# Graph-attention layer followed by a top-2 mixture-of-experts feed-forward layer

A Trainium2 kernel in raw Bass, and a series of changes to it. Each change is traced through the code, then its result is given.

The kernel keeps the batch in SBUF and works on pairs of batch items, `NP` pairs in all. The first loop normalizes `x`, gathers node features per edge and computes attention scores; the second weights and sums the edge values, adds them into `x_sb`, normalizes the sum into `u` and transposes it; the third runs the chosen experts. Each compute engine runs its own copy of a loop, mostly through `turns`, where turn `i` handles several pairs at different lags, and many loop buffers and PSUM banks have two slots chosen by the pair's parity. Semaphores, most of them raised once per pair, order the engines, and some slots are protected through the order of work inside a turn, with explicit extra waits in the last turns. Matrix work runs on `tensor`, many PSUM reads and the table functions on `scalar`, most elementwise work and the statistics on `vector`, and the reciprocal square roots on `gpsimd`.

## The inputs

The reference program's inputs, by name, type and shape:

~~~text
x: float32 [32, 256, 128]
adj: float32 [256, 256]
L0_gnn_W_lin: float32 [128, 128]
L0_gnn_W_val: float32 [128, 128]
L0_gnn_a: float32 [4, 32]
L0_gnn_W_out: float32 [128, 128]
L0_gnn_src: int32 [256]
L0_gnn_dst: int32 [256]
L0_ffn_Wr: float32 [128, 8]
L0_ffn_br: float32 [8]
L0_ffn_W1: float32 [8, 128, 256]
L0_ffn_b1: float32 [8, 256]
L0_ffn_W2: float32 [8, 256, 128]
L0_ffn_b2: float32 [8, 128]
L0_ffn_gamma: float32 [128]
L0_ffn_beta: float32 [128]
~~~

## The kernel

This version passes the check below. Parts that the changes do not touch are left out, as marked.

~~~python
import concourse.bass as bass
from concourse import mybir
from contextlib import ExitStack
def gnn_moe_program(nc, x, adj, nets, a_col, router, w1, w2, edges_row, edges_col, br, biases, gamma, beta, out):
    f32 = mybir.dt.float32
    f32r = mybir.dt.float32r
    i32 = mybir.dt.int32
    u32 = mybir.dt.uint32
    ALU = mybir.AluOpType
    ACT = mybir.ActivationFunctionType
    AX = mybir.AxisListType
    ACTIVATION, VECTOR = mybir.EngineType.Activation, mybir.EngineType.DVE
    P = 128
    B, N, D = x.shape
    C = N // P
    E = edges_row.shape[1]
    K = E // P
    H = 4
    DH = D // H
    X = br.shape[0]
    F = w1.shape[1] // X
    FC = F // P
    EW = F
    assert EW == FC * D
    TOP = 2
    ROWS = B * H
    G = 2
    NP = B // G
    T = G * C
    CAPACITY = float(-(-B * N * 5 // 4 // X))
    SLOPE = 0.2
    LN_EPS = 1e-5
    LOG_EPS = 1e-8
    LOW = -1e30
    ctx = ExitStack()
    with ctx:
        def sb(name, shape, dt=f32):
            return ctx.enter_context(nc.sbuf_tensor(name, shape, dt))
        def sem(name):
            return ctx.enter_context(nc.semaphore(name))
        x_sb = sb("x_sb", [P, B * N // P * D])
        v_sb = sb("v_sb", [P, B * K * D])
        uT_sb = v_sb
# ... lines 44 to 48 left out
        router_sb = sb("router_sb", [P, X])
        br_sb = sb("br_sb", [B, X])
        biases_sb = sb("biases_sb", [X, F + D])
        adj_sb = sb("adj_sb", [P, C * N])
        a_sb = sb("a_sb", [P, 1])
        a_heads = sb("a_heads", [P, H])
        ident = sb("ident", [P, P])
        ones = sb("ones", [P, P])
        minus_half = sb("minus_half", [P, T])
        minus_one = sb("minus_one", [P, T])
        ln_eps = sb("ln_eps", [P, T])
        log_eps = sb("log_eps", [P, 1])
        usum = sb("usum", [P, B])
        edges_row_i = sb("edges_row_i", [P, E], i32)
        edges_col_i = sb("edges_col_i", [P, 2 * K], i32)
        edges_col_f = sb("edges_col_f", [P, 2 * K])
        count_row = sb("count_row", [P, N])
        node_row = sb("node_row", [P, N])
        node_col = sb("node_col", [P, C])
# ... lines 68 to 81 left out
        adj_edge = sb("adj_edge", [P, K])
        log_adj = sb("log_adj", [P, K])
        same = sb("same", [P, E + 1])
        start_low = sb("start_low", [P, E])
        is_last = sb("is_last", [P, E])
        stats = sb("stats", [P, 2 * T * 6])
        mean_var = sb("mean_var", [P, 2 * T * 2])
        var_eps = sb("var_eps", [P, 2 * T])
        rstd = sb("rstd", [P, 2 * T])
        minus_mean = sb("minus_mean", [P, 2 * T])
        shift = sb("shift", [P, 2 * T])
        z = sb("z", [P, 2 * T * D])
        z_hi = sb("z_hi", [P, 2 * T * D], f32r)
        z_lo = sb("z_lo", [P, 2 * T * D], f32r)
        gathered = sb("gathered", [P, 2 * G * 2 * E])
        q_low = sb("q_low", [P, 2 * G * E])
        act_q = sb("act_q", [P, 2 * G * E])
        av = sb("av", [P, 2 * G * K * D])
        target_hot, adj_pick = av[:, 0:K * N], av[:, K * N:2 * K * N]
        yT = sb("yT", [P, 2 * G * N])
# ... lines 102 to 127 left out
        psum = ctx.enter_context(nc.psum_tensor("psum", [P, 8 * 512], f32))
        banks = [psum[:, n * 512:(n + 1) * 512] for n in range(8)]
        XCH = 8
        s_edges, s_nets, s_adj, s_route_in, s_w1_in, s_w2_in = (sem(n) for n in (
            "s_edges", "s_nets", "s_adj", "s_route_in", "s_w1_in", "s_w2_in"))
        s_x = [sem(f"s_x_in{n}") for n in range(XCH)]
        s_const, s_ident, s_heads, s_prep, s_prep_pe, s_sorted, s_hots, s_adj_pe, s_adj_dve, s_log = (
            sem(n) for n in ("s_const", "s_ident", "s_heads", "s_prep", "s_prep_pe", "s_sorted", "s_hots",
                             "s_adj_pe", "s_adj_dve", "s_log"))
        s_same, s_mm = sem("s_same"), sem("s_mm")
        s_stats, s_mv, s_ve, s_rstd, s_z, s_zhi, s_zlo, s_G, s_gt, s_vp, s_vs, s_lr, s_e = (
            sem(n) for n in ("s_stats", "s_mv", "s_ve", "s_rstd", "s_z", "s_zhi", "s_zlo", "s_G", "s_gt",
                             "s_vp", "s_vs", "s_lr", "s_e"))
        s_sm, s_sm_pe, s_sm_act = sem("s_sm"), sem("s_sm_pe"), sem("s_sm_act")
        s_av, s_y, s_ys, s_o, s_x1, s_shift, s_u_dve, s_u_act, s_t, s_ut = (
            sem(n) for n in ("s_av", "s_y", "s_ys", "s_o", "s_x1", "s_shift", "s_u_dve", "s_u_act", "s_t", "s_ut"))
        s_rt, s_rt_pe, s_rt_act = sem("s_rt"), sem("s_rt_pe"), sem("s_rt_act")
        s_w1_hi, s_w1_lo, s_uhi, s_ulo, s_xb = (sem(n) for n in ("s_w1_hi", "s_w1_lo", "s_uhi", "s_ulo", "s_xb"))
        s_w1, s_w2, s_h, s_gelu, s_f, s_s, s_tr, s_c, s_res, s_out = (
            sem(n) for n in ("s_w1", "s_w2", "s_h", "s_gelu", "s_f", "s_s", "s_tr", "s_c", "s_res", "s_out"))
        block = ctx.enter_context(nc.Block())
        def live(n):
            return not isinstance(n, int) or 0 <= n < NP
        def turns(eng, lag, turn, first=0):
            head = max(lag + lag % 2, 2)
            for i in range(first, head):
                turn(i, i % 2)
            with eng.Fori(head // 2, NP // 2) as j:
                turn(2 * j, 0)
                turn(2 * j + 1, 1)
            for i in range(NP, NP + lag):
                turn(i, i % 2)
        def cut(t, b, width, at=0, n=None):
            return t[:, bass.ds(b * width + at, width if n is None else n)]
        def load_offsets(engine, n):
            _, values = nc.values_load_multi_w_load_instructions(
                offsets_i[0:1, bass.ds(n * G * TOP, G * TOP)], engines=[engine], min_val=0, max_val=(X - 1) * EW,
                skip_runtime_bounds_check_because="the offsets are clamped to the table where they are computed")
            return values
        W_LIN, W_VAL, W_OUT = (nets_sb[:, n * D:(n + 1) * D] for n in range(3))
        def layer_norm_scale(pool, n, s, done):
            var = cut(mean_var, s, 2 * T).rearrange("p (t k) -> p t k", k=2)[:, :, 1]
            nc.gpsimd.tensor_tensor(cut(var_eps, s, T), var, ln_eps[:, :], ALU.add).then_inc(s_ve, 1)
            pool.wait_ge(s_ve, done + n + 1)
            nc.gpsimd.tensor_tensor(cut(rstd, s, T), cut(var_eps, s, T), minus_half[:, :],
                                    ALU.pow).then_inc(s_rstd, 1)
        def statistics(src, s):
            for t in range(T):
                last = nc.vector.bn_stats(cut(stats, s, T * 6, t * 6, 6), src[:, t * D:(t + 1) * D])
            last.then_inc(s_stats, 1)
        def means(s):
            for t in range(T):
                last = nc.vector.bn_aggr(cut(mean_var, s, T * 2, t * 2, 2), cut(stats, s, T * 6, t * 6, 6))
            last.then_inc(s_mv, 1)
        def normed(dst, src, s, slots, done):
            for t in slots:
                last = nc.vector.tensor_scalar(dst[:, t * D:(t + 1) * D], src[:, t * D:(t + 1) * D],
                                               cut(mean_var, s, 2 * T, 2 * t, 1), cut(rstd, s, T, t, 1),
                                               ALU.subtract, ALU.mult)
            last.then_inc(done, 1)
        @block.sync
        def _(sp):
            step = B // XCH
            def load_x(n):
                sp.dma_start(x_sb[:, n * step * C * D:(n + 1) * step * C * D]
                             .rearrange("p (b k) -> p b k", b=step),
                             x[n * step:(n + 1) * step].rearrange("b (p c) d -> p b (c d)", p=P)
                             ).then_inc(s_x[n], 16)
            sp.dma_start(edges_row_i[:], edges_row[0].partition_broadcast(P)).then_inc(s_edges, 16)
            sp.dma_start(edges_col_i[:], edges_col).then_inc(s_edges, 16)
            load_x(0)
            sp.dma_start(nets_sb[:], nets).then_inc(s_nets, 16)
            sp.dma_start(a_sb[:], a_col).then_inc(s_nets, 16)
            sp.dma_start(adj_sb[:].rearrange("p (c m) -> p c m", c=C),
                         adj.rearrange("(p c) m -> p c m", p=P)).then_inc(s_adj, 16)
            for n in range(1, XCH):
                load_x(n)
            sp.dma_start(router_sb[:], router).then_inc(s_route_in, 16)
            sp.dma_start(br_sb[:], br.partition_broadcast(B)).then_inc(s_route_in, 16)
            sp.dma_start(biases_sb[:], biases).then_inc(s_route_in, 16)
            sp.dma_start(gamma_sb[:], gamma.partition_broadcast(P)).then_inc(s_route_in, 16)
            sp.dma_start(beta_sb[:], beta.partition_broadcast(P)).then_inc(s_route_in, 16)
            sp.dma_start(w1_sb[:, 0:X * EW], w1).then_inc(s_w1_in, 16)
            sp.dma_start(w2_sb[:], w2).then_inc(s_w2_in, 16)
            with sp.Fori(0, NP) as n:
                sp.wait_ge(s_res, n + 1)
                sp.dma_start(out[bass.ds(n * G, G)].rearrange("b (p c) d -> p b (c d)", p=P),
                             cut(x_sb, n, T * D).rearrange("p (b k) -> p b k", b=G)).then_inc(s_out, 16)
            sp.wait_ge(s_out, 16 * NP)
        @block.gpsimd
        def _(pool):
            nc.gpsimd.iota(count_row[:], [[1, N]], base=0, channel_multiplier=0,
                           allow_small_or_imprecise_dtypes=True).then_inc(s_const, 1)
            nc.gpsimd.iota(edge_col[:], [[P, K]], base=0, channel_multiplier=1,
                           allow_small_or_imprecise_dtypes=True).then_inc(s_const, 1)
            nc.gpsimd.iota(node_col[:], [[1, C]], base=0, channel_multiplier=C,
                           allow_small_or_imprecise_dtypes=True).then_inc(s_const, 1)
            nc.gpsimd.iota(node_row[:].rearrange("p (c n) -> p c n", c=C), [[1, C], [C, P]], base=0,
                           channel_multiplier=0, allow_small_or_imprecise_dtypes=True).then_inc(s_const, 1)
            nc.gpsimd.memset(log_eps[:], LOG_EPS).then_inc(s_const, 1)
            nc.gpsimd.memset(same[:], 0.0).then_inc(s_const, 1)
            nc.gpsimd.memset(a_heads[:], 0.0).then_inc(s_const, 1)
            nc.gpsimd.memset(ones[:], 1.0).then_inc(s_const, 1)
            nc.gpsimd.memset(minus_half[:], -0.5).then_inc(s_const, 1)
            nc.gpsimd.memset(minus_one[:], -1.0).then_inc(s_const, 1)
            nc.gpsimd.memset(ln_eps[:], LN_EPS).then_inc(s_const, 1)
            nc.gpsimd.memset(ident[:], 0.0).then_inc(s_ident, 1)
            pool.wait_ge(s_ident, 1)
            nc.gpsimd.affine_select(out=ident[:], in_=ident[:], compare_op=ALU.not_equal, fill=1.0, base=0,
                                    pattern=[[-1, P]], channel_multiplier=1).then_inc(s_ident, 1)
            pool.wait_ge(s_const, 11)
            def turn(n, s):
                pool.wait_ge(s_mv, n + 1)
                layer_norm_scale(pool, n, s, 0)
            turn(0, 0)
            pool.wait_ge(s_sorted, 2)
            for c in range(C):
                nc.gpsimd.tensor_scalar(cut(source_of, c, E), cut(sorted_row, 0, E), node_col[:, c:c + 1], None,
                                        ALU.is_equal).then_inc(s_hots, 1)
            turn(1, 1)
            for k in range(K):
                nc.gpsimd.tensor_scalar(cut(target_hot, k, N), count_row[:], sorted_col[:, 2 * k + 1:2 * k + 2],
                                        None, ALU.is_equal).then_inc(s_hots, 1)
            turns(pool, 0, turn, 2)
            for k in range(K):
                nc.gpsimd.tensor_scalar(cut(spread, k, N), node_row[:], sorted_col[:, 2 * k:2 * k + 1], None,
                                        ALU.is_equal).then_inc(s_hots, 1)
            pool.wait_ge(s_same, 1)
            nc.gpsimd.tensor_scalar(start_low[:], same[:, 0:E], -LOW, LOW, ALU.mult, ALU.add).then_inc(s_hots, 1)
            nc.gpsimd.tensor_scalar(is_last[:], same[:, 1:E + 1], -1.0, 1.0, ALU.mult,
                                    ALU.add).then_inc(s_hots, 1)
            pool.wait_ge(s_w1_hi, 1)
            nc.gpsimd.tensor_tensor(w1_parts[:, X * EW:2 * X * EW], w1_sb[:, 0:X * EW],
                                    w1_parts[:, 0:X * EW].bitcast(f32), ALU.subtract).then_inc(s_w1_lo, 1)
            def turn(n, s):
                pool.wait_ge(s_mv, NP + n + 1)
                if not isinstance(n, int) or n >= 2:
                    pool.wait_ge(s_u_act, n - 1)
                    pool.wait_ge(s_u_dve, n - 1)
                mean = cut(mean_var, s, 2 * T).rearrange("p (t k) -> p t k", k=2)[:, :, 0]
                nc.gpsimd.tensor_tensor(cut(minus_mean, s, T), mean, minus_one[:, :], ALU.mult).then_inc(s_mm, 1)
                layer_norm_scale(pool, n, s, NP)
                pool.wait_ge(s_rstd, NP + n + 1)
                nc.gpsimd.tensor_tensor(cut(shift, s, T), cut(minus_mean, s, T), cut(rstd, s, T),
                                        ALU.mult).then_inc(s_shift, 1)
            turns(pool, 0, turn)
            pool.wait_ge(s_route_in, 16 * 5)
            def turn(i, r):
                if live(i):
                    pool.wait_ge(s_uhi, i + 1)
                    nc.gpsimd.tensor_tensor(cut(uT_lo, r, G * N), cut(uT_sb, i, G * N),
                                            cut(uT_hi, r, G * N).bitcast(f32), ALU.subtract).then_inc(s_ulo, 1)
                if live(i - 4):
                    pool.wait_ge(s_mv, 2 * NP + i - 4 + 1)
                    layer_norm_scale(pool, i - 4, r, 2 * NP)
                if live(i):
                    pair = cut(x_sb, i, T * D).rearrange("p (t d) -> p t d", t=T)
                    nc.gpsimd.tensor_tensor(pair, pair, beta_sb[:].unsqueeze(1).to_broadcast([P, T, D]),
                                            ALU.add).then_inc(s_xb, 1)
            turns(pool, 4, turn)
        @block.scalar
        def _(act):
            nc.scalar.preload_act_table_set("natural_log_exp_and_others")
            act.wait_ge(s_const, 11)
            act.wait_ge(s_nets, 32)
            for h in range(H):
                nc.scalar.copy(a_heads[h * DH:(h + 1) * DH, h:h + 1],
                               a_sb[h * DH:(h + 1) * DH, :]).then_inc(s_heads, 1)
            act.wait_ge(s_prep_pe, 2)
            act.wait_ge(s_prep, PREP_GATHER)
            nc.scalar.copy(sorted_row[:], banks[6]).then_inc(s_sorted, 1)
            nc.scalar.copy(sorted_col[:], banks[7][:, 0:2 * K]).then_inc(s_sorted, 1)
            def turn(i, r):
                if live(i - 2):
                    n, s = i - 2, r
                    act.wait_ge(s_z, n + 1)
                    nc.scalar.copy(cut(z_hi, s, T * D), cut(z, s, T * D)).then_inc(s_zhi, 1)
                if live(i - 3):
                    n, s = i - 3, (r + 1) % 2
                    act.wait_ge(s_G, n + 1)
                    nc.scalar.copy(cut(gathered, s, G * 2 * E), psum[:, 2 * s * 512:(2 * s + G) * 512]
                                   ).then_inc(s_gt, 1)
                if live(i - 4):
                    n, s = i - 4, r
                    act.wait_ge(s_vp, n + 1)
                    nc.scalar.mul(cut(q_low, s, G * E), banks[4 + s], SLOPE)
                    nc.scalar.copy(cut(v_sb, n, G * K * D), banks[6]).then_inc(s_vs, 1)
            turns(act, 4, turn)
            act.wait_ge(s_adj_dve, 2)
            nc.scalar.activation(log_adj[:], adj_edge[:], ACT.Ln, bias=log_eps[:]).then_inc(s_log, 1)
            act.wait_ge(s_sm, SM_SHIFTED)
            nc.scalar.activation(expo[:], shifted[:], ACT.Exp).then_inc(s_sm_act, 1)
            act.wait_ge(s_w1_in, 16)
            nc.scalar.copy(w1_parts[:, 0:X * EW], w1_sb[:, 0:X * EW]).then_inc(s_w1_hi, 1)
            def turn(i, r):
                if live(i - 2):
                    n, s = i - 2, r
                    act.wait_ge(s_y, n + 1)
                    nc.scalar.copy(cut(yT, s, G * N), banks[s]).then_inc(s_ys, 1)
                if live(i - 8):
                    n, s = i - 8, r
                    act.wait_ge(s_t, n + 1)
                    for g in range(G):
                        last = nc.scalar.activation(cut(uT_sb, n, G * N, g * N, N),
                                                    banks[4 + s][:, g * N:(g + 1) * N], ACT.Copy,
                                                    accum_out=cut(usum, n, G, g, 1))
                    last.then_inc(s_ut, 1)
                if live(i - 6):
                    n, s = i - 6, r
                    act.wait_ge(s_shift, n + 1)
                    if isinstance(i, int) and i >= NP:
                        act.wait_ge(s_t, n - 1)
                    for c in range(C):
                        t = C + c
                        last = nc.scalar.activation(cut(u, s * T + t, D), cut(x_sb, n, T * D, t * D, D),
                                                    ACT.Identity, bias=cut(shift, s, T, t, 1),
                                                    scale=cut(rstd, s, T, t, 1))
                    last.then_inc(s_u_act, 1)
            turns(act, 8, turn)
            for n, (at, src) in enumerate(((0, 1), (3, 7))):
                act.wait_ge(s_rt, (RT_MAX1, RT_MAX2)[n])
                nc.scalar.activation(route[:, (src + 2) * X:(src + 3) * X], route[:, src * X:(src + 1) * X],
                                     ACT.Exp, bias=small[:, at:at + 1],
                                     accum_out=small[:, at + 1:at + 2]).then_inc(s_rt_act, 1)
            act.wait_ge(s_rt, RT_DIFF)
            nc.scalar.activation(small[:, 8:9], small[:, 7:8], ACT.Exp).then_inc(s_rt_act, 1)
            nc.scalar.preload_act_table(ACT.Gelu)
            def split_u(n, s):
                nc.scalar.copy(cut(uT_hi, s, G * N), cut(uT_sb, n, G * N)).then_inc(s_uhi, 1)
# ... lines 357 to 362 left out
            split_u(0, 0)
            act.wait_ge(s_w1_lo, 1)
            act.wait_ge(s_rt, RT_OFFSETS)
            offsets = load_offsets(ACTIVATION, 0)
            for g in range(G):
                choose_w1(0, g, offsets)
            act.wait_ge(s_rt, RT_B1)
            def turn(n, s):
                more = live(n + 1) and not (isinstance(n, int) and n == NP - 1)
                offsets = load_offsets(ACTIVATION, n + 1) if more else None
                for g in range(G):
                    act.wait_ge(s_h, G * n + g + 1)
                    for k in range(TOP):
                        for c in range(FC):
                            last = nc.scalar.activation(
                                cut(hT, ((s * G + g) * TOP + k) * FC + c, N),
                                banks[2 * g + k][:, c * N:(c + 1) * N], ACT.Gelu,
                                bias=b1_sel[:, bass.ds(n * G + g + (c * TOP + k) * B, 1)])
                    last.then_inc(s_gelu, 1)
                    if more:
                        if g == 0:
                            split_u(n + 1, (s + 1) % 2)
                        choose_w1((s + 1) % 2, g, offsets)
            for n in range(2):
                turn(n, n)
            with act.Fori(1, NP // 2 - 1) as j:
                turn(2 * j, 0)
                turn(2 * j + 1, 1)
            for n in range(NP - 2, NP):
                turn(n, n % 2)
        @block.vector
        def _(dve):
            prep = [0]
            def chain(ins, s, n, hold=True):
                n[0] += 1
                ins.then_inc(s, 1)
                if hold:
                    dve.wait_ge(s, n[0])
            dve.wait_ge(s_edges, 32)
            dve.wait_ge(s_const, 11)
            chain(nc.vector.tensor_copy(edges_col_f[:], edges_col_i[:]), s_prep, prep)
            chain(nc.vector.tensor_copy(edges_col_r[:], edges_col_f[:]), s_prep, prep, False)
            chain(nc.vector.tensor_copy(ones_r[:], ones[:]), s_prep, prep, False)
            chain(nc.vector.scalar_tensor_tensor(out=key_row[:], in0=edges_row_i[:], scalar=float(E),
                                                 in1=count_row[:], op0=ALU.mult, op1=ALU.add),
                  s_prep, prep, False)
            chain(nc.vector.scalar_tensor_tensor(out=key_col[:], in0=edges_col_f[:, 0:K], scalar=float(E),
                                                 in1=edge_col[:], op0=ALU.mult, op1=ALU.add), s_prep, prep)
            for k in range(K):
                chain(nc.vector.tensor_scalar(cut(before, k, E), key_row[:], key_col[:, k:k + 1], None,
                                              ALU.is_lt), s_prep, prep, k == K - 1)
            chain(nc.vector.tensor_reduce(rank[:], before[:].rearrange("p (k e) -> p k e", k=K),
                                          AX.X, ALU.add), s_prep, prep)
            for k in range(K):
                for q in range(2):
                    chain(nc.vector.tensor_scalar(cut(placed, 2 * k + q, E), count_row[:], rank[:, k:k + 1],
                                                  edges_col_f[:, q * K + k:q * K + k + 1],
                                                  ALU.is_equal, ALU.mult), s_prep, prep, False)
            assert prep[0] == PREP_PLACED
            for k in range(K):
# ... lines 423 to 425 left out
            def turn(i, r):
                if isinstance(i, int) and i in (0, 2):
                    dve.wait_ge(s_x[i // 2], 16)
                if live(i - 1):
                    dve.wait_ge(s_stats, i)
                if live(i - 2):
                    n, s = i - 2, r
                    dve.wait_ge(s_rstd, n + 1)
                    normed(cut(z, s, T * D), cut(x_sb, n, T * D), s, range(T), s_z)
                if live(i - 1):
                    means((r + 1) % 2)
                if live(i):
                    statistics(cut(x_sb, i, T * D), r)
                if live(i - 2):
                    n, s = i - 2, r
                    dve.wait_ge(s_zhi, n + 1)
                    nc.vector.tensor_tensor(cut(z_lo, s, T * D), cut(z, s, T * D),
                                            cut(z_hi, s, T * D).bitcast(f32), ALU.subtract).then_inc(s_zlo, 1)
                if live(i - 4):
                    n, s = i - 4, r
                    dve.wait_ge(s_vs, n + 1)
                    nc.vector.tensor_tensor(cut(act_q, s, G * E), banks[4 + s], cut(q_low, s, G * E),
                                            ALU.max).then_inc(s_lr, 1)
# ... lines 449 to 464 left out
            dve.wait_ge(s_adj_pe, 1)
            nc.vector.tensor_tensor(adj_pick, banks[5], target_hot, ALU.mult).then_inc(s_adj_dve, 1)
            dve.wait_ge(s_adj_dve, 1)
            nc.vector.tensor_reduce(adj_edge[:], adj_pick.rearrange("p (k m) -> p k m", k=K),
                                    AX.X, ALU.add).then_inc(s_adj_dve, 1)
            nc.vector.tensor_tensor(same[:, 1:E], sorted_row[:, 1:E], sorted_row[:, 0:E - 1],
                                    ALU.is_equal).then_inc(s_same, 1)
            for n in range(2, XCH):
                dve.wait_ge(s_x[n], 16)
            turns(dve, 4, turn, 4)
            sm = [0]
            dve.wait_ge(s_e, NP)
            dve.wait_ge(s_log, 1)
            for k in range(K):
# ... lines 479 to 489 left out
            chain(nc.vector.tensor_tensor_scan(seg_max[:, ::-1], same[0:ROWS, E:0:-1], at_last[:, ::-1], 0.0,
                                               ALU.mult, ALU.add), s_sm, sm)
            chain(nc.vector.tensor_tensor(shifted[:], logits, seg_max[:], ALU.subtract), s_sm, sm, False)
            assert sm[0] == SM_SHIFTED
            dve.wait_ge(s_sm_act, 1)
            chain(nc.vector.tensor_tensor_scan(scan[:], same[0:ROWS, 0:E], expo[:], 0.0, ALU.mult, ALU.add),
                  s_sm, sm)
            chain(nc.vector.tensor_tensor(at_last[:], scan[:], is_last[0:ROWS], ALU.mult), s_sm, sm)
            chain(nc.vector.tensor_tensor_scan(seg_sum[:, ::-1], same[0:ROWS, E:0:-1], at_last[:, ::-1], 0.0,
                                               ALU.mult, ALU.add), s_sm, sm)
            chain(nc.vector.reciprocal(scan[:], seg_sum[:]), s_sm, sm)
            chain(nc.vector.tensor_tensor(attn[:], expo[:], scan[:], ALU.mult), s_sm, sm, False)
            assert sm[0] == SM_ATTN
            dve.wait_ge(s_sm_pe, 2)
            chain(nc.vector.tensor_copy(attn_e[:].rearrange("p (b k h) -> p b k h", b=B, k=K),
                                        banks[5][:, 0:K * ROWS].rearrange("p (k b h) -> p b k h", k=K, b=B)),
                  s_sm, sm)
            def scaled(n, s, i):
                dve.wait_ge(s_shift, n + 1)
                if isinstance(i, int) and i >= NP:
                    dve.wait_ge(s_t, n - 1)
                for t in range(C):
                    last = nc.vector.tensor_scalar(cut(u, s * T + t, D), cut(x_sb, n, T * D, t * D, D),
                                                   cut(rstd, s, T, t, 1), cut(shift, s, T, t, 1),
                                                   ALU.mult, ALU.add)
                last.then_inc(s_u_dve, 1)
            def turn(i, r):
                if live(i - 3):
                    n, s = i - 3, (r + 1) % 2
                    pair = cut(x_sb, n, T * D)
                    dve.wait_ge(s_o, n + 1)
                    nc.vector.tensor_tensor(pair, banks[2 + s], pair, ALU.add).then_inc(s_x1, 1)
                if live(i):
                    if isinstance(i, int) and i == 2:
                        dve.wait_ge(s_y, 1)
                    weights = attn_e[:].rearrange("p (b k h) -> p (b k) h", b=B, k=K)
                    weights = weights[:, bass.ds(i * G * K, G * K)].unsqueeze(3)
                    nc.vector.tensor_tensor(
                        cut(av, r, G * K * D).rearrange("p (k h d) -> p k h d", k=G * K, h=H),
                        cut(v_sb, i, G * K * D).rearrange("p (k h d) -> p k h d", k=G * K, h=H),
                        weights.to_broadcast([P, G * K, H, DH]), ALU.mult).then_inc(s_av, 1)
                if live(i - 3):
                    dve.wait_ge(s_x1, i - 3 + 1)
                if live(i - 4):
                    dve.wait_ge(s_stats, NP + i - 4 + 1)
                if live(i - 6):
                    scaled(i - 6, r, i)
                if live(i - 3):
                    statistics(cut(x_sb, i - 3, T * D), (r + 1) % 2)
                if live(i - 4):
                    means(r)
            turns(dve, 6, turn)
            rt = [0]
            def col(n):
                return route[:, n * X:(n + 1) * X]
            def softmax(at, out_at, src, n_act):
                chain(nc.vector.tensor_reduce(small[:, at:at + 1], src, AX.X, ALU.max, negate=True),
                      s_rt, rt, False)
                dve.wait_ge(s_rt_act, n_act)
                chain(nc.vector.reciprocal(small[:, at + 2:at + 3], small[:, at + 1:at + 2]), s_rt, rt)
                chain(nc.vector.tensor_scalar(col(out_at + 2), col(out_at + 1), small[:, at + 2:at + 3], None,
                                              ALU.mult), s_rt, rt)
            dve.wait_ge(s_route_in, 16 * 5)
            dve.wait_ge(s_rt_pe, 1)
            chain(nc.vector.scalar_tensor_tensor(out=col(1), in0=banks[6][0:B, 0:X], scalar=1.0 / N,
                                                 in1=br_sb[:], op0=ALU.mult, op1=ALU.add), s_rt, rt)
            softmax(0, 2, col(1), 1)
            assert rt[0] == RT_PROBS
# ... lines 558 to 603 left out
            def rows(i, r):
                if live(i - 3):
                    statistics(banks[6 + (r + 1) % 2], (r + 1) % 2)
                    dve.wait_ge(s_stats, 2 * NP + i - 3 + 1)
                if live(i - 4):
                    n, s = i - 4, r
                    dve.wait_ge(s_rstd, 2 * NP + n + 1)
                    dve.wait_ge(s_xb, n + 1)
                    if isinstance(n, int) and n == NP - 1:
                        dve.wait_ge(s_c, NP)
                    for t in range(T):
                        tile = cut(x_sb, n, T * D, t * D, D)
# ... lines 616 to 629 left out
                if live(i - 3):
                    n, s = i - 3, (r + 1) % 2
                    dve.wait_ge(s_mv, 2 * NP + n + 1)
                    for t in range(T):
                        last = nc.vector.scalar_tensor_tensor(
# ... lines 635 to 638 left out
            def turn(i, r):
                if live(i - 3):
                    dve.wait_ge(s_tr, i - 3 + 1)
                drain = isinstance(i, int) and i == NP
                if drain:
                    rows(i, r)
                if live(i - 2):
                    n, s = i - 2, r
                    dve.wait_ge(s_f, n + 1)
                    for g in range(G):
                        last = nc.vector.scalar_tensor_tensor(
                            out=cut(sT, s * G + g, N), in0=banks[4 + s][:, g * N:(g + 1) * N],
                            scalar=cut(b2_mix, n, G, g, 1), in1=cut(uT_sb, n, G * N, g * N, N),
                            op0=ALU.add, op1=ALU.add)
                    last.then_inc(s_s, 1)
                if not drain:
                    rows(i, r)
            turns(dve, 4, turn)
        @block.tensor
        def _(pe):
            def mm(out_, lhsT, rhs, start=True, stop=True):
                return nc.tensor.matmul(out_, lhsT, rhs, start=start, stop=stop)
            pe.wait_ge(s_const, 11)
            pe.wait_ge(s_prep, PREP_PLACED)
            for k in range(K):
                last = mm(banks[6], ones_r[:], cut(placed, k, 2 * E), k == 0, k == K - 1)
            last.then_inc(s_prep_pe, 1)
            pe.wait_ge(s_prep, PREP_PLACE)
            for j in range(K):
                for k in range(K):
                    last = mm(banks[7][:, 2 * j:2 * j + 2], cut(place, k, E, j * P, P),
                              edges_col_r[:].rearrange("p (q k) -> p k q", k=K)[:, k], k == 0, k == K - 1)
# ... lines 671 to 681 left out
            def turn(i, r):
                if live(i - 2):
                    n, s = i - 2, r
                    pe.wait_ge(s_zlo, n + 1)
                    for g in range(G):
                        for c in range(C):
                            for part in (z_hi, z_lo):
                                last = mm(banks[2 * s + g], cut(part, s * T + g * C + c, D),
                                          cut(gather, c, 2 * E),
                                          c == 0 and part is z_hi, c == C - 1 and part is z_lo)
                    last.then_inc(s_G, 1)
                if live(i - 3):
                    n, s = i - 3, (r + 1) % 2
                    pe.wait_ge(s_gt, n + 1)
                    for g in range(G):
                        mm(banks[4 + s][:, g * E:(g + 1) * E], W_LIN, cut(gathered, s * G + g, 2 * E, 0, E))
                    if not isinstance(n, int) or n >= 1:
                        pe.wait_ge(s_vs, n)
                    for g in range(G):
                        for k in range(K):
                            last = mm(banks[6][:, (g * K + k) * D:(g * K + k + 1) * D],
                                      cut(gathered, s * G + g, 2 * E, E + k * P, P), W_VAL)
                    last.then_inc(s_vp, 1)
                if live(i - 4):
                    n, s = i - 4, r
                    pe.wait_ge(s_lr, n + 1)
                    for m in range(G * K):
                        last = mm(cut(banks[7], n, G * K * H, m * H, H), cut(act_q, s * G * K + m, P), a_heads[:])
                    last.then_inc(s_e, 1)
            for i in range(4):
                turn(i, i % 2)
            pe.wait_ge(s_adj_dve, 1)
            turns(pe, 4, turn, 4)
            pe.wait_ge(s_ident, 2)
            pe.wait_ge(s_sm, SM_LOGITS)
            for k in range(K):
                last = nc.tensor.transpose(banks[5][0:ROWS, k * P:(k + 1) * P], cut(logits_e, k, ROWS), ident[:])
            last.then_inc(s_sm_pe, 1)
            pe.wait_ge(s_sm, SM_ATTN)
            for k in range(K):
                last = nc.tensor.transpose(banks[5][:, k * ROWS:(k + 1) * ROWS], attn[:, k * P:(k + 1) * P],
                                           ident[0:ROWS, 0:ROWS])
            last.then_inc(s_sm_pe, 1)
            def turn(i, r):
                if live(i - 7):
                    n, s = i - 7, (r + 1) % 2
                    pe.wait_ge(s_u_dve, n + 1)
                    pe.wait_ge(s_u_act, n + 1)
                    for t in range(T):
                        last = nc.tensor.transpose(banks[4 + s][:, t * P:(t + 1) * P],
                                                   cut(u, s * T + t, D), ident[:])
                    last.then_inc(s_t, 1)
                if live(i - 1):
                    n, s = i - 1, (r + 1) % 2
                    pe.wait_ge(s_av, n + 1)
                    for g in range(G):
                        for k in range(K):
                            last = mm(banks[s][:, g * N:(g + 1) * N], cut(av, (s * G + g) * K + k, D),
                                      cut(spread, k, N), k == 0, k == K - 1)
                    last.then_inc(s_y, 1)
                if live(i - 2):
                    n, s = i - 2, r
                    pe.wait_ge(s_ys, n + 1)
                    if isinstance(n, int) and n == NP - 1:
                        pe.wait_ge(s_x1, n - 1)
                    for t in range(T):
                        last = mm(banks[2 + s][:, t * D:(t + 1) * D], cut(yT, s * T + t, P), W_OUT)
                    last.then_inc(s_o, 1)
            turns(pe, 7, turn)
            pe.wait_ge(s_route_in, 16 * 5)
            pe.wait_ge(s_ut, NP)
            mm(banks[6][0:B, 0:X], usum[:], router_sb[:]).then_inc(s_rt_pe, 1)
            pe.wait_ge(s_rt, RT_PROBS)
            mm(banks[7][0:B, 0:X], ones[0:B, 0:B], route[:, 4 * X:5 * X]).then_inc(s_rt_pe, 1)
            pe.wait_ge(s_rt, RT_SPREAD)
            mm(banks[7][:, 0:B * 2 * TOP], ones[0:B, :], spread_w[:]).then_inc(s_rt_pe, 1)
            pe.wait_ge(s_rt, RT_DENSE)
            for m in range(TOP + 1):
# ... lines 760 to 767 left out
            def turned_back(n, s):
                pe.wait_ge(s_s, n + 1)
                for t in range(T):
                    last = nc.tensor.transpose(banks[6 + s][:, t * P:(t + 1) * P], cut(sT, s * T + t, P), ident[:])
                last.then_inc(s_tr, 1)
            def turn(i, r):
                drain = isinstance(i, int) and i == NP
                for g in range(G):
                    if live(i):
                        n, s = i, r
                        pe.wait_ge(s_w1, G * n + g + 1)
                        if g == 0:
                            pe.wait_ge(s_ulo, n + 1)
                        if not isinstance(n, int) or n >= 1:
                            pe.wait_ge(s_gelu, G * (n - 1) + g + 1)
                        for k in range(TOP):
                            for c in range(FC):
                                m = (s * G + g) * TOP + k
                                for half, part in ((0, uT_hi), (0, uT_lo), (1, uT_hi)):
                                    last = mm(banks[2 * g + k][:, c * N:(c + 1) * N],
                                              cut(w1_sel, 2 * m + half, EW, c * P, P),
                                              cut(part, s * G + g, N),
                                              (half, part) == (0, uT_hi), half == 1)
                        last.then_inc(s_h, 1)
                    if live(i - 2) and g == 0 and not drain:
                        turned_back(i - 2, r)
                    if live(i - 1):
                        n, s = i - 1, (r + 1) % 2
                        if g == 0:
                            pe.wait_ge(s_w2, n + 1)
                        pe.wait_ge(s_gelu, G * n + g + 1)
                        for k in range(TOP):
                            for c in range(FC):
                                m = (s * G + g) * TOP + k
                                last = mm(banks[4 + s][:, g * N:(g + 1) * N], cut(w2_sel, m * FC + c, D),
                                          cut(hT, m * FC + c, N), k == 0 and c == 0,
                                          k == TOP - 1 and c == FC - 1)
                        if g == G - 1:
                            last.then_inc(s_f, 1)
                if drain:
                    turned_back(i - 2, r)
            turns(pe, 2, turn)
PREP_PLACED = 12
PREP_PLACE = 14
PREP_GATHER = 18
SM_LOGITS = 2
SM_SHIFTED = 6
SM_ATTN = 11
RT_MAX1 = 2
RT_PROBS = 4
RT_MAX2 = 8
RT_DIFF = 12
RT_SPREAD = 19
RT_OFFSETS = 22
RT_DENSE = 25
RT_TURNED = 26
RT_B1 = 27
def kernel(**inputs):
# ... lines 826 to 830 left out
    P = 128
    W1, b1, W2 = get["L0_ffn_W1"], get["L0_ffn_b1"], get["L0_ffn_W2"]
    X, D, F = W1.shape
    src, dst = get["L0_gnn_src"], get["L0_gnn_dst"]
    K = src.shape[0] // P
# ... lines 836 to 852 left out
    for name, a in arrays.items():
        a = np.ascontiguousarray(a)
        given[f"in_{name}"] = a
        args.append(nc.dram_tensor(f"in_{name}", a.shape, mybir.dt.from_np(a.dtype), kind="ExternalInput").ap())
    args.append(nc.dram_tensor("out_y", get["x"].shape, mybir.dt.float32, kind="ExternalOutput").ap())
# ... lines 858 to 861 left out
~~~

## The check

Each version is built for the chip and then run in the instruction-level simulator with its race detector on. The run must end, and the outputs must be finite and agree with the reference within bounds. A version can fail by a data race (a PSUM bank conflict among them), a semaphore race, a deadlock, NaN or inf, wrong values, a read of memory that it has not written, or a refusal by the build. The simulator fills memory that was never written with NaN and refuses most reads of bytes that still belong to an earlier tile.

## Change 1, to the kernel above

~~~diff
--- before.py
+++ after.py
@@ -324,16 +324,16 @@
                     n, s = i - 2, r
                     act.wait_ge(s_y, n + 1)
                     nc.scalar.copy(cut(yT, s, G * N), banks[s]).then_inc(s_ys, 1)
-                if live(i - 8):
-                    n, s = i - 8, r
+                if live(i - 7):
+                    n, s = i - 7, (r + 1) % 2
                     act.wait_ge(s_t, n + 1)
                     for g in range(G):
                         last = nc.scalar.activation(cut(uT_sb, n, G * N, g * N, N),
                                                     banks[4 + s][:, g * N:(g + 1) * N], ACT.Copy,
                                                     accum_out=cut(usum, n, G, g, 1))
                     last.then_inc(s_ut, 1)
-                if live(i - 6):
-                    n, s = i - 6, r
+                if live(i - 5):
+                    n, s = i - 5, (r + 1) % 2
                     act.wait_ge(s_shift, n + 1)
                     if isinstance(i, int) and i >= NP:
                         act.wait_ge(s_t, n - 1)
~~~

In the `scalar` engine's second loop, the copy of the transposed `u` into `uT_sb` moves from pair `i - 8` to `i - 7`, and the ACTIVATEs that fill half of `u` move from `i - 6` to `i - 5`. Two things are to be checked: whether every slot of `u` has been transposed before it is rewritten, and whether the earlier `s_shift` and `s_t` waits can always be met.

The ACTIVATEs for pair `n = i - 5` write slot `(r + 1) % 2`, last used by pair `i - 7`. Earlier in the same turn the copy of pair `i - 7` executes `act.wait_ge(s_t, n + 1)`, so `s_t` is at least `i - 6`. That count rises on the last of a pair's transposes, and the Trainium skill (TensorE: Matmul & The Clock Gate) has matmuls complete in program order. The first reuse is at `i = 7`; the last fill is at `i = NP + 4`, where pair `NP - 3` is still live. Every rewritten slot has been transposed.

`s_shift` at `i - 4` needs `means` from `vector`'s turn `i - 1` and fills through pair `i - 7`, made in `vector`'s turn `i - 1` and `scalar`'s turn `i - 2`. `s_t` at `i - 6` rises at the head of `tensor`'s turn `i`, which needs those fills and `s_ys` from `scalar`'s turn `i - 1`. `vector`'s turn `i - 1` needs `s_o` from `tensor`'s turn `i - 2`. The tail wait repeats the count `i - 6`. No need leads back to `scalar`'s turn `i`.

Verdict: it passes the check.

Result: the version passed the check.

## Change 2, to the kernel above

~~~diff
--- before.py
+++ after.py
@@ -340,7 +340,7 @@
                     for c in range(C):
                         t = C + c
                         last = nc.scalar.activation(cut(u, s * T + t, D), cut(x_sb, n, T * D, t * D, D),
-                                                    ACT.Identity, bias=cut(shift, s, T, t, 1),
+                                                    ACT.Identity, bias=cut(shift, s, C, c, 1),
                                                     scale=cut(rstd, s, T, t, 1))
                     last.then_inc(s_u_act, 1)
             turns(act, 8, turn)
~~~

The bias of the `scalar` engine's ACTIVATEs that fill `u` is now taken from `cut(shift, s, C, c, 1)` instead of `cut(shift, s, T, t, 1)`. Two things are to be checked: whether column `s * C + c` of `shift` holds the value computed for pair `n`, block `C + c`, and whether the `s_u_act` wait on `gpsimd` protects the columns read from being rewritten too early.

`gpsimd` writes `cut(shift, s, T)`. One 512-column bank fills `G * N` columns of `yT`, so `N` is 256, `C` is 2 and `T` is 4. Slot 0 is columns 0 to 3, slot 1 is columns 4 to 7, and block `C + c` sits in column `4 * s + 2 + c`. The new operand names column `2 * s + c`. For slot 0 that is blocks 0 and 1, so even pairs get wrong values; for slot 1 it is columns 2 and 3, which belong to slot 0.

Before writing pair `n`, `gpsimd` executes `pool.wait_ge(s_u_act, n - 1)`, which covers the ACTIVATEs through pair `n - 2`. Pair 1's ACTIVATEs read columns 2 and 3. For pair 2, `gpsimd` writes columns 0 to 3 after `s_u_act >= 1`, a count that pair 0 alone supplies. Its `s_mv` wait leads to `vector`'s turn 6, while `scalar` fills pair 1 in turn 7.

Nothing orders that write behind pair 1's reads. The race is met inside the loop, while wrong values show only when the outputs are compared.

Verdict: it fails with a data race.

Result: the version failed with a data race.

~~~text
RaceCondition: Single-core race (core 0)
WRITE(shift) without proper synchronization with prior op READ(shift) which is Activation instruction #82, but this WRITE is only synchronized with Activation instructions through #80.
Prior Instruction I-385 : ACT Activation wait:S[s_shift]>=2 out=[dt.float32@u_set+768:[[1024, 128], [1, 128]]] in=[dt.float32@x_sb_set+768:[[8192, 128], [1, 128]], dt.float32@shift_set+2:[[8, 128], [1, 1]], dt.float32@rstd_set+6:[[8, 128], [1, 1]], 0] func=ActivationFunctionType.Identity 
Current Instruction I-189 :  PL TensorTensor wait:S[s_rstd]>=R[Pool_tmp_177] out=[dt.float32@shift_set:[[8, 128], [1, 4]]] in=[dt.float32@minus_mean_set:[[8, 128], [1, 4]], dt.float32@rstd_set:[[8, 128], [1, 4]]] op=AluOpType.mult  update:S[s_shift]++1
~~~

## Change 3, to the kernel above

~~~diff
--- before.py
+++ after.py
@@ -235,7 +235,7 @@
             pool.wait_ge(s_ident, 1)
             nc.gpsimd.affine_select(out=ident[:], in_=ident[:], compare_op=ALU.not_equal, fill=1.0, base=0,
                                     pattern=[[-1, P]], channel_multiplier=1).then_inc(s_ident, 1)
-            pool.wait_ge(s_const, 11)
+            pool.wait_ge(s_const, 10)
             def turn(n, s):
                 pool.wait_ge(s_mv, n + 1)
                 layer_norm_scale(pool, n, s, 0)
~~~

The `gpsimd` engine's wait on `s_const` before its first layer-norm turn asks for 10 instead of 11, while `scalar`, `vector` and `tensor` still wait for 11. Two things are to be checked: whether `count_row`, `node_col` and `node_row` are complete before `gpsimd` compares against them, and whether the write of `ln_eps` is complete before `layer_norm_scale` first reads it.

`s_const` rises once for each of eleven instructions, in code order: `count_row` is the 1st, `node_col` the 3rd, `node_row` the 4th, `minus_half` the 9th, `minus_one` the 10th and `ln_eps` the 11th. By the Trainium skill (GPSIMD Engine Reference), a Q7 core starts the next instruction when it has finished its share of the one before, and an instruction completes when all eight cores are done. Completions therefore come in code order, and a count of 10 covers the first ten writes. `count_row`, `node_col` and `node_row` are among them.

The count does not cover `ln_eps`; two other lines do. `pool.wait_ge(s_ident, 1)` waits for the memset of `ident`, which stands behind that of `ln_eps` in the same queue. Then `turn(0, 0)` opens with `pool.wait_ge(s_mv, n + 1)`. `s_mv` is raised by `means` on `vector`, whose program passes `dve.wait_ge(s_const, 11)` before any `means`. All eleven writes are complete before `layer_norm_scale` reads `ln_eps[:, :]`.

Verdict: it passes the check.

Result: the version passed the check.

## Change 4, to the kernel above

~~~diff
--- before.py
+++ after.py
@@ -532,7 +532,8 @@
                     dve.wait_ge(s_x1, i - 3 + 1)
                 if live(i - 4):
                     dve.wait_ge(s_stats, NP + i - 4 + 1)
-                if live(i - 6):
+                drain = isinstance(i, int) and i >= NP + 2
+                if live(i - 6) and not drain:
                     scaled(i - 6, r, i)
                 if live(i - 3):
                     statistics(cut(x_sb, i - 3, T * D), (r + 1) % 2)
~~~

In the `vector` engine's second loop, `scaled` is now called only while `i` is not a Python integer of at least `NP + 2`. Two things are to be checked: whether `s_u_dve` still reaches every count that `tensor` and `gpsimd` wait for, and whether `gpsimd` has finished with a slot of `mean_var` before `means(r)` rewrites it.

In the second loop `scaled` raises `s_u_dve` once per pair. It is now called for `i = 6` to `NP + 1`, so the count ends at `NP - 4`. `tensor` waits for counts up to `NP` and `gpsimd` for counts up to `NP - 2`. `tensor` would starve at pair `NP - 4`, in its turn `NP + 3`, and `gpsimd` at pair `NP - 2`.

In turn `i`, `means(r)` writes pair `i - 4` over pair `i - 6` in `mean_var`. `gpsimd` reads that slot for `minus_mean` and for `var_eps` before raising `s_shift`. What told `vector` so was `dve.wait_ge(s_shift, n + 1)` inside `scaled(i - 6, r, i)`. At `i = NP + 2` the call is skipped. The last count seen, `NP - 4`, covers pairs through `NP - 5`, and the `s_o` wait leads through `tensor`'s turn `NP + 1` only to pair `NP - 6`.

So `bn_aggr` for pair `NP - 2` can overwrite the variances that `gpsimd` reads for pair `NP - 4`. The race comes before the starvation: `gpsimd` enters pair `NP - 2` only on the `s_mv` count that these writes raise.

Verdict: it fails with a data race.

Result: the version failed with a data race.

~~~text
RaceCondition: Single-core race (core 0)
WRITE(mean_var) without proper synchronization with prior op READ(mean_var) which is Pool instruction #109, but this WRITE is only synchronized with Pool instructions through #107.
Prior Instruction I-185 :  PL TensorTensor out=[dt.float32@var_eps_set:[[8, 128], [1, 4]]] in=[dt.float32@mean_var_set+1:[[16, 128], [2, 4]], dt.float32@ln_eps_set:[[4, 128], [1, 4]]] op=AluOpType.add  update:S[s_ve]++1
Current Instruction I-1471 : DVE BNStatsAggregate out=[dt.float32@mean_var_set:[[16, 128], [1, 2]]] in=[dt.float32@stats_set:[[48, 128], [1, 6]]] 
~~~

## Change 5, on top of change 3

~~~diff
--- before.py
+++ after.py
@@ -55,7 +55,6 @@
         ident = sb("ident", [P, P])
         ones = sb("ones", [P, P])
         minus_half = sb("minus_half", [P, T])
-        minus_one = sb("minus_one", [P, T])
         ln_eps = sb("ln_eps", [P, T])
         log_eps = sb("log_eps", [P, 1])
         usum = sb("usum", [P, B])
@@ -88,8 +87,7 @@
         mean_var = sb("mean_var", [P, 2 * T * 2])
         var_eps = sb("var_eps", [P, 2 * T])
         rstd = sb("rstd", [P, 2 * T])
-        minus_mean = sb("minus_mean", [P, 2 * T])
-        shift = sb("shift", [P, 2 * T])
+        shift = sb("shift", [P, 2 * C])
         z = sb("z", [P, 2 * T * D])
         z_hi = sb("z_hi", [P, 2 * T * D], f32r)
         z_lo = sb("z_lo", [P, 2 * T * D], f32r)
@@ -134,7 +132,7 @@
         s_const, s_ident, s_heads, s_prep, s_prep_pe, s_sorted, s_hots, s_adj_pe, s_adj_dve, s_log = (
             sem(n) for n in ("s_const", "s_ident", "s_heads", "s_prep", "s_prep_pe", "s_sorted", "s_hots",
                              "s_adj_pe", "s_adj_dve", "s_log"))
-        s_same, s_mm = sem("s_same"), sem("s_mm")
+        s_same = sem("s_same")
         s_stats, s_mv, s_ve, s_rstd, s_z, s_zhi, s_zlo, s_G, s_gt, s_vp, s_vs, s_lr, s_e = (
             sem(n) for n in ("s_stats", "s_mv", "s_ve", "s_rstd", "s_z", "s_zhi", "s_zlo", "s_G", "s_gt",
                              "s_vp", "s_vs", "s_lr", "s_e"))
@@ -229,7 +227,6 @@
             nc.gpsimd.memset(a_heads[:], 0.0).then_inc(s_const, 1)
             nc.gpsimd.memset(ones[:], 1.0).then_inc(s_const, 1)
             nc.gpsimd.memset(minus_half[:], -0.5).then_inc(s_const, 1)
-            nc.gpsimd.memset(minus_one[:], -1.0).then_inc(s_const, 1)
             nc.gpsimd.memset(ln_eps[:], LN_EPS).then_inc(s_const, 1)
             nc.gpsimd.memset(ident[:], 0.0).then_inc(s_ident, 1)
             pool.wait_ge(s_ident, 1)
@@ -263,13 +260,7 @@
                 pool.wait_ge(s_mv, NP + n + 1)
                 if not isinstance(n, int) or n >= 2:
                     pool.wait_ge(s_u_act, n - 1)
-                    pool.wait_ge(s_u_dve, n - 1)
-                mean = cut(mean_var, s, 2 * T).rearrange("p (t k) -> p t k", k=2)[:, :, 0]
-                nc.gpsimd.tensor_tensor(cut(minus_mean, s, T), mean, minus_one[:, :], ALU.mult).then_inc(s_mm, 1)
                 layer_norm_scale(pool, n, s, NP)
-                pool.wait_ge(s_rstd, NP + n + 1)
-                nc.gpsimd.tensor_tensor(cut(shift, s, T), cut(minus_mean, s, T), cut(rstd, s, T),
-                                        ALU.mult).then_inc(s_shift, 1)
             turns(pool, 0, turn)
             pool.wait_ge(s_route_in, 16 * 5)
             def turn(i, r):
@@ -288,7 +279,7 @@
         @block.scalar
         def _(act):
             nc.scalar.preload_act_table_set("natural_log_exp_and_others")
-            act.wait_ge(s_const, 11)
+            act.wait_ge(s_const, 10)
             act.wait_ge(s_nets, 32)
             for h in range(H):
                 nc.scalar.copy(a_heads[h * DH:(h + 1) * DH, h:h + 1],
@@ -340,7 +331,7 @@
                     for c in range(C):
                         t = C + c
                         last = nc.scalar.activation(cut(u, s * T + t, D), cut(x_sb, n, T * D, t * D, D),
-                                                    ACT.Identity, bias=cut(shift, s, T, t, 1),
+                                                    ACT.Identity, bias=cut(shift, s, C, c, 1),
                                                     scale=cut(rstd, s, T, t, 1))
                     last.then_inc(s_u_act, 1)
             turns(act, 8, turn)
@@ -399,7 +390,7 @@
                 if hold:
                     dve.wait_ge(s, n[0])
             dve.wait_ge(s_edges, 32)
-            dve.wait_ge(s_const, 11)
+            dve.wait_ge(s_const, 10)
             chain(nc.vector.tensor_copy(edges_col_f[:], edges_col_i[:]), s_prep, prep)
             chain(nc.vector.tensor_copy(edges_col_r[:], edges_col_f[:]), s_prep, prep, False)
             chain(nc.vector.tensor_copy(ones_r[:], ones[:]), s_prep, prep, False)
@@ -505,14 +496,14 @@
                                         banks[5][:, 0:K * ROWS].rearrange("p (k b h) -> p b k h", k=K, b=B)),
                   s_sm, sm)
             def scaled(n, s, i):
-                dve.wait_ge(s_shift, n + 1)
+                dve.wait_ge(s_rstd, NP + n + 1)
                 if isinstance(i, int) and i >= NP:
                     dve.wait_ge(s_t, n - 1)
-                for t in range(C):
-                    last = nc.vector.tensor_scalar(cut(u, s * T + t, D), cut(x_sb, n, T * D, t * D, D),
-                                                   cut(rstd, s, T, t, 1), cut(shift, s, T, t, 1),
-                                                   ALU.mult, ALU.add)
-                last.then_inc(s_u_dve, 1)
+                mean = cut(mean_var, s, 2 * T).rearrange("p (t k) -> p t k", k=2)[:, C:T, 0]
+                nc.vector.scalar_tensor_tensor(out=cut(shift, s, C), in0=mean, scalar=-1.0,
+                                               in1=cut(rstd, s, T, C, C), op0=ALU.mult,
+                                               op1=ALU.mult).then_inc(s_shift, 1)
+                normed(cut(u, s, T * D), cut(x_sb, n, T * D), s, range(C), s_u_dve)
             def turn(i, r):
                 if live(i - 3):
                     n, s = i - 3, (r + 1) % 2
@@ -532,12 +523,17 @@
                     dve.wait_ge(s_x1, i - 3 + 1)
                 if live(i - 4):
                     dve.wait_ge(s_stats, NP + i - 4 + 1)
-                if live(i - 6):
+                drain = isinstance(i, int) and i >= NP + 2
+                if live(i - 6) and not drain:
                     scaled(i - 6, r, i)
                 if live(i - 3):
                     statistics(cut(x_sb, i - 3, T * D), (r + 1) % 2)
                 if live(i - 4):
+                    if isinstance(i, int) and i == NP + 3:
+                        dve.wait_ge(s_u_dve, NP - 2)
                     means(r)
+                if live(i - 6) and drain:
+                    scaled(i - 6, r, i)
             turns(dve, 6, turn)
             rt = [0]
             def col(n):
@@ -658,7 +654,7 @@
         def _(pe):
             def mm(out_, lhsT, rhs, start=True, stop=True):
                 return nc.tensor.matmul(out_, lhsT, rhs, start=start, stop=stop)
-            pe.wait_ge(s_const, 11)
+            pe.wait_ge(s_const, 10)
             pe.wait_ge(s_prep, PREP_PLACED)
             for k in range(K):
                 last = mm(banks[6], ones_r[:], cut(placed, k, 2 * E), k == 0, k == K - 1)
~~~

The computation of `shift` moves from `gpsimd` to `scaled` on `vector`, which fills its half of `u` through `normed`; `minus_one` and `minus_mean` go, `shift` narrows, and late `scaled` calls follow `means`. Two things are to be checked: whether `mean_var` still holds pair `n`'s means when `scaled` reads it, and whether `s_u_dve` can reach `NP - 2` where `vector` waits for it.

`scaled(i - 6, r, i)` reads slot `r` of `mean_var` for `shift` and as a scalar operand in `normed`. Through turn `NP + 1` it stands ahead of `means(r)`, so the slot still holds pair `i - 6`. At `i = 6`, `normed` for pair 0 raises only `s_u_dve`, which `vector` does not wait for in that turn. The newest of its own instructions covered by a wait is the pair add, through `dve.wait_ge(s_x1, i - 3 + 1)`, ahead of `normed`. The `bn_aggr` of pair 2 then rewrites the slot with no semaphore behind those reads. Here the detector's rule is broken; a chip's Vector queue is a strict FIFO, and five instructions stand between the first `normed` and that write.

`s_u_dve` is raised `NP - 4` times through turn `NP + 1` and once more at `NP + 2`, giving `NP - 3`. At `NP + 3`, `vector` waits for `NP - 2` before its own next `scaled`, so it would block. The late call at `NP + 2` also finds pair `NP - 2`'s means. Both faults lie in the tail; the race is met at `i = 6`.

Verdict: it fails with a data race.

Result: the version failed with a data race.

~~~text
RaceCondition: Single-core race (core 0)
WRITE(mean_var) without proper synchronization with prior op READ(mean_var) which is DVE instruction #290, but this WRITE is only synchronized with DVE instructions through #287.
Prior Instruction I-1297 : DVE TensorScalarPtr out=[dt.float32@u_set:[[1024, 128], [1, 128]]] in=[dt.float32@x_sb_set:R[DVE_tmp_1304][[8192, 128], [1, 128]], dt.float32@mean_var_set:[[16, 128], [1, 1]], dt.float32@rstd_set:[[8, 128], [1, 1]]] op0=AluOpType.subtract reverse0=False op1=AluOpType.mult reverse1=False apply_transpose=False is_tensor_scalar_addr=False is_scalar_tensor_tensor=False is_tensor_tensor_scan=False negate_second_output=False 
Current Instruction I-1335 : DVE BNStatsAggregate out=[dt.float32@mean_var_set:[[16, 128], [1, 2]]] in=[dt.float32@stats_set:[[48, 128], [1, 6]]] 
~~~

## Change 6, to the kernel above

~~~diff
--- before.py
+++ after.py
@@ -505,14 +505,14 @@
                                         banks[5][:, 0:K * ROWS].rearrange("p (k b h) -> p b k h", k=K, b=B)),
                   s_sm, sm)
             def scaled(n, s, i):
-                dve.wait_ge(s_shift, n + 1)
+                dve.wait_ge(s_rstd, NP + n + 1)
                 if isinstance(i, int) and i >= NP:
                     dve.wait_ge(s_t, n - 1)
-                for t in range(C):
-                    last = nc.vector.tensor_scalar(cut(u, s * T + t, D), cut(x_sb, n, T * D, t * D, D),
-                                                   cut(rstd, s, T, t, 1), cut(shift, s, T, t, 1),
-                                                   ALU.mult, ALU.add)
-                last.then_inc(s_u_dve, 1)
+                mean = cut(mean_var, s, 2 * T).rearrange("p (t k) -> p t k", k=2)[:, C:T, 0]
+                nc.vector.scalar_tensor_tensor(out=cut(shift, s, C), in0=mean, scalar=-1.0,
+                                               in1=cut(rstd, s, T, C, C), op0=ALU.mult,
+                                               op1=ALU.mult).then_inc(s_shift, 1)
+                normed(cut(u, s, T * D), cut(x_sb, n, T * D), s, range(C), s_u_dve)
             def turn(i, r):
                 if live(i - 3):
                     n, s = i - 3, (r + 1) % 2
@@ -532,8 +532,9 @@
                     dve.wait_ge(s_x1, i - 3 + 1)
                 if live(i - 4):
                     dve.wait_ge(s_stats, NP + i - 4 + 1)
-                if live(i - 6):
-                    scaled(i - 6, r, i)
+                drain = isinstance(i, int) and i >= NP + 2
+                if live(i - 5) and not drain:
+                    scaled(i - 5, (r + 1) % 2, i)
                 if live(i - 3):
                     statistics(cut(x_sb, i - 3, T * D), (r + 1) % 2)
                 if live(i - 4):
~~~

On `vector`, `scaled` now writes `shift` itself and fills `u` through `normed`; it runs for pair `i - 5` instead of `i - 6`, and not from `i = NP + 2` on. Two things are to be checked: whether `shift`, which `gpsimd` also writes, holds pair `n`'s values when `s_shift` reaches `n + 1`, and whether `s_u_dve` is incremented for every pair.

`scaled` on `vector` writes `cut(shift, s, C)` and raises `s_shift`; `gpsimd` still writes `cut(shift, s, T)` and raises the same semaphore. A 512-column bank fills `G * N` columns of `yT`, so `C` is 2 and `T` is 4. For pair 0, `vector` writes columns 0 and 1 and `gpsimd` writes columns 0 to 3. `vector`, in turn 5, is released by `dve.wait_ge(s_rstd, NP + n + 1)`, and `gpsimd` by `pool.wait_ge(s_rstd, NP + n + 1)`: the same count, `NP + 1`. Neither waits for the other's write, so columns 0 and 1 are written twice in no order. With two increments per pair, `s_shift` at `n + 1` also no longer means that pair `n` is in place.

`scaled` runs for `i = 5` to `NP + 1`, pairs 0 to `NP - 4`, so `s_u_dve` ends at `NP - 3`. `tensor` at pair `NP - 3` and `gpsimd` at pair `NP - 1` both ask for `NP - 2` and would starve. That shortage is felt only at the end of the loop, while the two writes of `shift` collide at pair 0.

Verdict: it fails with a data race.

Result: the version failed with a data race.

~~~text
RaceCondition: Single-core race (core 0)
WRITE(shift) without proper synchronization with prior op WRITE(shift) which is DVE instruction #279, but this WRITE is only synchronized with DVE instructions through #276.
Prior Instruction I-1261 : DVE TensorScalarPtr wait:S[s_rstd]>=17 out=[dt.float32@shift_set:[[8, 128], [1, 2]]] in=[dt.float32@mean_var_set+4:[[16, 128], [2, 2]], -1, dt.float32@rstd_set+2:[[8, 128], [1, 2]]] op0=AluOpType.mult reverse0=False op1=AluOpType.mult reverse1=False apply_transpose=False is_tensor_scalar_addr=False is_scalar_tensor_tensor=True is_tensor_tensor_scan=False negate_second_output=False  update:S[s_shift]++1
[cut]
~~~
